# A change to a kernel

A Trainium2 kernel in Tile. Each change is traced through the code before it is run; then its result is given, and at the end why.

## The inputs

From the reference program:

~~~python
kernel_name = 'mk_prb_d1_jaxref_r4_6372e9'
_drawn_inputs = setup_inputs
def setup_inputs(seed: int=0):
    np.random.seed(seed)
    _w = jnp.asarray
    def _L0_attn_setup():
        import jax, jax.numpy as jnp
        import numpy as np
        EMBED_DIM = 256
        NUM_HEADS = 16
        HEAD_DIM = EMBED_DIM // NUM_HEADS
        NUM_FEATS = 64
        YAT_EPS = 0.1
        BATCH = 4
        SEQ = 1024
        def _spherical_features(x, projection):
            x_norm = x / (jnp.linalg.norm(x, axis=-1, keepdims=True) + 1e-08)
            proj = jnp.einsum('bhsd,hfd->bhsf', x_norm, projection)
            return jax.nn.relu(proj) + YAT_EPS
        key = jax.random.key(seed)
        ks = jax.random.split(key, 6)
        s = 1.0 / np.sqrt(EMBED_DIM)
        return {'x': jax.random.normal(ks[0], (BATCH, SEQ, EMBED_DIM), jnp.float32), 'Wq': jax.random.normal(ks[1], (EMBED_DIM, EMBED_DIM), jnp.float32) * s, 'bq': jnp.zeros((EMBED_DIM,), jnp.float32), 'Wk': jax.random.normal(ks[2], (EMBED_DIM, EMBED_DIM), jnp.float32) * s, 'bk': jnp.zeros((EMBED_DIM,), jnp.float32), 'Wv': jax.random.normal(ks[3], (EMBED_DIM, EMBED_DIM), jnp.float32) * s, 'bv': jnp.zeros((EMBED_DIM,), jnp.float32), 'Wo': jax.random.normal(ks[4], (EMBED_DIM, EMBED_DIM), jnp.float32) * s, 'bo': jnp.zeros((EMBED_DIM,), jnp.float32), 'projection': jax.random.normal(ks[5], (NUM_HEADS, NUM_FEATS, HEAD_DIM), jnp.float32)}
    _L0_attn_in = _L0_attn_setup()
    def _L0_ffn_setup():
        import jax, jax.numpy as jnp
        import numpy as np
        NUM_EXPERTS = 8
        TOP_K = 2
        CAP_RATIO = 1.25
        INIT_STD = 0.02
        key = jax.random.key(seed)
        k1, k2, k3, k4 = jax.random.split(key, 4)
        B, T, H, F = (4, 512, 256, 1024)
        x = jax.random.normal(k1, (B, T, H), jnp.float32)
        router_w = jax.random.normal(k2, (NUM_EXPERTS, H), jnp.float32) * INIT_STD
        w1 = jax.random.normal(k3, (NUM_EXPERTS, H, F), jnp.float32) * INIT_STD
        w2 = jax.random.normal(k4, (NUM_EXPERTS, F, H), jnp.float32) * INIT_STD
        return {'x': x, 'router_w': router_w, 'w1': w1, 'w2': w2}
    _L0_ffn_in = _L0_ffn_setup()
    _d = {'L0_attn_x': _L0_attn_in['x'], 'L0_attn_Wq': _L0_attn_in['Wq'], 'L0_attn_bq': _L0_attn_in['bq'], 'L0_attn_Wk': _L0_attn_in['Wk'], 'L0_attn_bk': _L0_attn_in['bk'], 'L0_attn_Wv': _L0_attn_in['Wv'], 'L0_attn_bv': _L0_attn_in['bv'], 'L0_attn_Wo': _L0_attn_in['Wo'], 'L0_attn_bo': _L0_attn_in['bo'], 'L0_attn_projection': _L0_attn_in['projection'], 'L0_ffn_router_w': _L0_ffn_in['router_w'], 'L0_ffn_w1': _L0_ffn_in['w1'], 'L0_ffn_w2': _L0_ffn_in['w2']}
    _x0 = _d['L0_attn_x']
    _d['L0_attn_x'] = jax.random.normal(jax.random.fold_in(jax.random.key(seed), 1), (8, 1024, 256), dtype=_x0.dtype)
    del _x0
    return _d
def setup_inputs(seed=0):
    import zlib
    import numpy as np
    out = dict(_drawn_inputs(seed))
    spreads = {'L0_attn_bq': (0.0, 0.8),
     'L0_attn_bk': (0.0, 0.8),
     'L0_attn_bv': (0.0, 0.1),
     'L0_attn_bo': (0.0, 0.1)}
    factors = {'L0_attn_Wq': 5.889, 'L0_attn_Wk': 5.289, 'L0_attn_Wv': 2.89, 'L0_attn_projection': 8.0}
    for name, (base, spread) in spreads.items():
        noise = np.random.default_rng([zlib.crc32(name.encode()), seed]).standard_normal(out[name].shape)
        drawn = base * np.exp(spread * noise) if base else spread * noise
        out[name] = jnp.asarray(drawn.astype(out[name].dtype))
    for name, factor in factors.items():
        out[name] = (out[name] * factor).astype(out[name].dtype)
    return out
~~~

## The kernel

This version passes the check below.

~~~python
from contextlib import ExitStack
import concourse.bass as bass
import concourse.tile as tile
from concourse.ap import dram_disjoint_views
from concourse import mybir
from concourse.engine_type import EngineType
from concourse.masks import make_identity
from concourse._compat import with_exitstack
F32 = mybir.dt.float32
F32R = mybir.dt.float32r
BF16 = mybir.dt.bfloat16
I32 = mybir.dt.int32
AF = mybir.ActivationFunctionType
ALU = mybir.AluOpType
AX = mybir.AxisListType
P = 128
B, S, D = 8, 1024, 256
NTOK = B * S
H, HD, NF = 16, 16, 64
E, FF = 8, 1024
CAP = int(1.25 * NTOK * 2 / E) + 1
TPE = -(-CAP // P)
SLOTS = TPE * P
TPH = 4
HB = NTOK // (TPH * P)
QKV_N = 3 * D + E
RT = 8
DUMP = 4 * P
NV1 = 9
NKP = 3
KACT = True
QDVE = False
NFC = FF // P
T1 = 16
DLY = (0.5, 1.5, 0.5)
OB = 1
SKEW = 2
SYNC = mybir.DependencyInfo(mybir.DependencyClass.Sync, mybir.DependencyReason.DATA)
@with_exitstack
def kernel_body(
    ctx: ExitStack,
    tc: tile.TileContext,
    x: bass.AP,
    xT: bass.AP,
    wf: bass.AP,
    bqk: bass.AP,
    bv: bass.AP,
    Wo: bass.AP,
    bo: bass.AP,
    proj: bass.AP,
    w1: bass.AP,
    w2: bass.AP,
    out: bass.AP,
):
    nc = tc.nc
    dram = ctx.enter_context(tc.tile_pool(name="dram", bufs=1, space=bass.MemoryType.DRAM))
    xn_d = dram.tile([NTOK + DUMP, D], F32, name="xn_d")
    tbl = dram.tile([E * SLOTS, 2], I32, name="tbl")
    const = ctx.enter_context(tc.tile_pool(name="const", bufs=1))
    ident = const.tile([P, P], F32, name="ident")
    make_identity(nc, ident)
    cnt_f = const.tile([P, E], F32, name="cnt_f")
    nc.vector.memset(cnt_f, 0.0)
    def split(dst_hi, dst_lo, src, neg=False, hi_eng=None):
        sc = -1.0 if neg else 1.0
        nc.scalar.mul(dst_hi, src, sc)
        if neg:
            nc.vector.scalar_tensor_tensor(
                dst_lo, src, -1.0, dst_hi.bitcast(F32), ALU.mult, ALU.subtract
            )
        else:
            nc.vector.tensor_tensor(dst_lo, src, dst_hi.bitcast(F32), ALU.subtract)
    psA = ctx.enter_context(tc.tile_pool(name="psA", bufs=2, space=bass.MemoryType.PSUM))
    psB = ctx.enter_context(tc.tile_pool(name="psB", bufs=5, space=bass.MemoryType.PSUM))
    psC = ctx.enter_context(tc.tile_pool(name="psC", bufs=1, space=bass.MemoryType.PSUM))
    nc.scalar.preload_act_table_set("natural_log_exp_and_others")
    tblv = dram_disjoint_views(tbl, 2 * RT)
    outv = dram_disjoint_views(out, 4)
    cstack = ctx.enter_context(ExitStack())
    astack = ctx.enter_context(ExitStack())
    cc = cstack.enter_context(tc.tile_pool(name="cc", bufs=1))
    keep = cstack.enter_context(tc.tile_pool(name="keep", bufs=6))
    ac = astack.enter_context(tc.tile_pool(name="ac", bufs=1, side="right"))
    wk = astack.enter_context(tc.tile_pool(name="wk", bufs=2, side="right"))
    def rsqrt(dst, v, n, tag):
        l = wk.tile([P, n], F32, tag=tag + "l", name="rs_l")
        nc.scalar.activation(l, v, AF.Ln)
        r = wk.tile([P, n], F32, tag=tag + "r", name="rs_r")
        nc.scalar.activation(r, l, AF.Exp, scale=-0.5)
        t = wk.tile([P, n], F32, tag=tag + "t", name="rs_t")
        nc.vector.tensor_tensor(t, r, r, ALU.mult)
        nc.vector.scalar_tensor_tensor(t, t, -0.5, v, ALU.mult, ALU.mult)
        nc.vector.scalar_tensor_tensor(dst, t, 1.5, r, ALU.add, ALU.mult)
    lns = {}
    def tiles(ap, hb):
        return ap[hb * TPH * P : (hb + 1) * TPH * P, :].rearrange("(t p) d -> p t d", p=P)
    def stage_l(hb):
        xt = wk.tile([P, TPH, D], F32, tag="xt", name="xt", bufs=3)
        nc.sync.dma_start(xt, tiles(x, hb))
        st = wk.tile([P, TPH, 6], F32, tag="st", name="st")
        mv = wk.tile([P, TPH, 2], F32, tag="mv", name="mv")
        for t in range(TPH):
            nc.vector.bn_stats(st[:, t, :], xt[:, t, :])
            nc.vector.bn_aggr(mv[:, t, :], st[:, t, :])
        ve = wk.tile([P, TPH], F32, tag="ve", name="ve")
        nc.vector.tensor_scalar(ve, mv[:, :, 1], 1e-5, None, ALU.add)
        rstd = keep.tile([P, TPH], F32, tag="rstd", name="rstd")
        rsqrt(rstd, ve, TPH, "ln")
        nmr = keep.tile([P, TPH], F32, tag="nmean", name="nmean")
        nc.vector.scalar_tensor_tensor(nmr, mv[:, :, 0], -1.0, rstd, ALU.mult, ALU.mult)
        lns[hb] = rstd, nmr
        yield 0.5
        for t in range(TPH):
            nc.scalar.activation(
                xt[:, t, :], xt[:, t, :], AF.Identity, bias=nmr[:, t : t + 1], scale=rstd[:, t : t + 1]
            )
        nc.sync.dma_start(tiles(xn_d, hb), xt)
        yield 0.5
    whi = ac.tile([P, 2, QKV_N], F32R, name="whi")
    wlo = ac.tile([P, 2, QKV_N], F32R, name="wlo")
    bbc = ac.tile([P, 2 * D], F32, name="bbc")
    ufull = ac.tile([P, P], BF16, name="ufull")
    ustr = ac.tile([P, P], BF16, name="ustr")
    wexp = ac.tile([P, RT, E], F32, name="wexp")
    v1s = [ac.tile([P, H, 32], F32, name=f"v1_{i}") for i in range(NV1)]
    kps = [ac.tile([P, H, NF + 1], F32, name=f"kp_{i}") for i in range(NKP)]
    wohi = cc.tile([P, 2, D], F32R, name="wohi")
    wolo = cc.tile([P, 2, D], F32R, name="wolo")
    bobc = cc.tile([P, D], F32, name="bobc")
    phi = cc.tile([P, 4, D], F32R, name="phi")
    plo = cc.tile([P, 4, D], F32R, name="plo")
    c01 = cc.tile([P, 1], F32, name="c01")
    nums = [cc.tile([P, 8, 32], F32, name=f"num_{i}") for i in range(2)]
    dens = [cc.tile([P, 8, 32], F32, name=f"den_{i}") for i in range(2)]
    qts = {}
    kvp = {}
    nds = {}
    lgs = {}
    ents = {}
    qks = {}
    def rows(hb, tp):
        xw = wk.tile([P, 2, 2 * P], F32, tag="xw", name="xw", bufs=2)
        xhi = wk.tile([P, 2, 2 * P], F32R, tag="xhi", name="xhi", bufs=3)
        xlo = wk.tile([P, 2, 2 * P], F32R, tag="xlo", name="xlo", bufs=2)
        r0 = (hb * TPH + 2 * tp) * P
        nc.sync.dma_start(xw, xT[:, r0 : r0 + 2 * P].rearrange("(k p) n -> p k n", p=P))
        split(xhi, xlo, xw)
        xts[hb, tp] = xhi, xlo
    xts = {}
    def stage_a(hb):
        if hb == 0:
            rows(0, 0)
        b, hh = divmod(hb, 2)
        rstd = lns[hb][0]
        qk = wk.tile([P, TPH, 2 * D], F32, tag="qk", name="qk", bufs=3)
        if hh == 0:
            lgs[b] = wk.tile([P, RT, E], F32, tag="lg", name="lg")
        lg = lgs[b]
        ss = wk.tile([P, TPH, 2 * H], F32, tag="ss", name="ss")
        for tp in range(TPH // 2):
            xhi, xlo = xts.pop((hb, tp))
            for i in range(2):
                if i == 1 and tp == 0:
                    rows(hb, 1)
                    yield 0.4
                if i == 0 and tp == 1 and hb + 1 < HB:
                    rows(hb + 1, 0)
                    yield 0.4
                t = 2 * tp + i
                pqk = psB.tile([P, 512], F32, tag="mm", name="pqk")
                pv = psB.tile([P, 512], F32, tag="mm", name="pv")
                n = 0
                for k in range(2):
                    for a, w in ((xhi, whi), (xhi, wlo), (xlo, whi)):
                        c = slice(i * P, (i + 1) * P)
                        nc.tensor.matmul(pqk, a[:, k, c], w[:, k, 0:512], start=n == 0, stop=n == 5)
                        nc.tensor.matmul(pv[:, : D + E], a[:, k, c], w[:, k, 512:], start=n == 0, stop=n == 5)
                        n += 1
                    yield 1.0
                r = rstd[:, t : t + 1]
                nc.vector.scalar_tensor_tensor(qk[:, t, :], pqk, r, bbc, ALU.mult, ALU.add)
                v1 = v1s[(hb * TPH + t) % NV1]
                nc.scalar.mul(v1[:, :, 0:HD], pv[:, :D].rearrange("p (h d) -> p h d", d=HD), r)
                nc.scalar.mul(lg[:, hh * TPH + t, :], pv[:, D : D + E], r)
                sq = wk.tile([P, 512], F32, tag="sq", name="sq")
                nc.scalar.activation(sq, qk[:, t, :], AF.Square)
                nc.vector.tensor_reduce(
                    ss[:, t, :], sq.rearrange("p (h d) -> p h d", d=HD), axis=AX.X, op=ALU.add
                )
        sv = ss.rearrange("p t h -> p (t h)")
        nc.vector.tensor_scalar(sv, sv, 1e-30, None, ALU.max)
        rs = wk.tile([P, TPH * 2 * H], F32, tag="rs", name="rs")
        rsqrt(rs, sv, TPH * 2 * H, "nm")
        rn = wk.tile([P, TPH, 2 * H], F32, tag="rn", name="rn")
        nv = rn.rearrange("p t h -> p (t h)")
        nc.scalar.activation(nv, rs, AF.Ln, scale=1e-8, bias=1.0)
        nc.scalar.activation(nv, nv, AF.Exp, scale=-1.0)
        nc.gpsimd.tensor_tensor(nv, nv, rs, ALU.mult)
        for g in (slice(H, 2 * H), slice(0, H)):
            for t in range(TPH):
                q3 = qk[:, t, :].rearrange("p (h d) -> p h d", d=HD)[:, g, :]
                nc.gpsimd.tensor_tensor(q3, q3, rn[:, t, g].unsqueeze(2).to_broadcast([P, H, HD]), ALU.mult)
        qks[hb] = qk
    with tc.tile_pool(name="ini", bufs=1) as ini:
        wst = ini.tile([P, 2, QKV_N], F32, name="wst")
        for k in range(2):
            nc.sync.dma_start(wst[:, k, :], wf[k * P : (k + 1) * P, :])
        one = ini.tile([P, P], F32, name="one")
        nc.vector.memset(one, 1.0 / D)
        rows(0, 0)
        l0 = stage_l(0)
        next(l0)
        for v1 in v1s:
            nc.gpsimd.memset(v1, 0.0)
            nc.gpsimd.memset(v1[:, :, 16:17], 1.0)
        for kp in kps:
            nc.gpsimd.memset(kp[:, :, NF : NF + 1], 1.0)
        for c in (slice(0, 512), slice(512, QKV_N)):
            n = c.stop - c.start
            pm = psB.tile([P, 512], F32, tag="mm", name="pm")
            for k in range(2):
                nc.tensor.matmul(pm[:, :n], one, wst[:, k, c], start=k == 0, stop=k == 1)
            for k in range(2):
                nc.vector.tensor_tensor(wst[:, k, c], wst[:, k, c], pm[:, :n], ALU.subtract)
                split(whi[:, k, c], wlo[:, k, c], wst[:, k, c])
        nc.sync.dma_start(bbc, bqk.partition_broadcast(P))
        for _ in l0:
            pass
        for _ in stage_l(1):
            pass
        for _ in stage_a(0):
            pass
        prs = ini.tile([P, 4, D], F32, name="prs")
        nc.sync.dma_start(prs, proj)
        split(phi, plo, prs)
        wost = ini.tile([P, 2, D], F32, name="wost")
        nc.sync.dma_start(wost, Wo.rearrange("(k p) n -> p k n", p=P))
        nc.sync.dma_start(bobc, bo.partition_broadcast(P))
        bvc = ini.tile([P, 2], F32, name="bvc")
        nc.sync.dma_start(bvc, bv.rearrange("(k p) -> p k", p=P), allow_slow_non_contiguous=True)
        nc.vector.memset(c01, 0.1)
        for i in range(2):
            nc.gpsimd.memset(nums[i], 0.0)
            nc.gpsimd.memset(dens[i], 0.0)
        nc.vector.memset(ufull, 1.0)
        nc.gpsimd.memset(ustr, 0.0)
        nc.gpsimd.affine_select(
            ustr, ustr, pattern=[[-1, P]], compare_op=ALU.is_ge, fill=1.0, base=0, channel_multiplier=1
        )
        wexp_i = ini.tile([P, RT, E], I32, name="wexp_i")
        nc.gpsimd.iota(wexp_i, pattern=[[0, RT], [-1, E]], base=E, channel_multiplier=0)
        nc.vector.tensor_copy(wexp, wexp_i)
        tinit = ini.tile([P, E, TPE, 2], I32, name="tinit")
        nc.gpsimd.memset(tinit, 0)
        for t in range(TPE):
            nc.gpsimd.iota(
                tinit[:, :, t, 0], pattern=[[0, E]], base=NTOK + t % 4 * P, channel_multiplier=1
            )
        nc.sync.dma_start(tbl.rearrange("(e p t) c -> p e t c", e=E, p=P), tinit)
        zrow = ini.tile([P, 4, D], F32, name="zrow")
        nc.gpsimd.memset(zrow, 0.0)
        for a in (xn_d, out):
            nc.sync.dma_start(a[NTOK : NTOK + DUMP, :].rearrange("(t p) d -> p t d", p=P), zrow)
        split(wohi, wolo, wost, neg=True)
        bvf = ini.tile([P, 2, P], F32, name="bvf")
        nc.vector.tensor_copy(bvf, bvc.unsqueeze(2).to_broadcast([P, 2, P]))
        pbv = psB.tile([P, 512], F32, tag="mm", name="pbv")
        for k in range(2):
            nc.tensor.matmul(pbv[:, :D], bvf[:, k, :], wost[:, k, :], start=k == 0, stop=k == 1)
        nc.vector.tensor_tensor(bobc, bobc, pbv[:, :D], ALU.add)
    wc = cstack.enter_context(tc.tile_pool(name="wc", bufs=2, reuse_waits="tile"))
    def stage_r(b):
        lg = lgs.pop(b)
        tok0 = b * RT * P
        N3 = [P, RT, E]
        def w3(name):
            return wk.tile(N3, F32, tag="r_" + name, name="r_" + name)
        def w2t(name):
            return wk.tile([P, RT], F32, tag="r_" + name, name="r_" + name)
        def bc(a):
            return a.unsqueeze(2).to_broadcast(N3)
        def pick(l, m, name):
            nc.vector.tensor_reduce(m, l, axis=AX.X, op=ALU.max)
            s = w3("s" + name)
            nc.vector.tensor_tensor(s, l, bc(m), ALU.is_equal)
            nc.vector.tensor_tensor(s, s, wexp, ALU.mult)
            iw = w2t("iw" + name)
            nc.vector.tensor_reduce(iw, s, axis=AX.X, op=ALU.max)
            oh = w3("oh" + name)
            nc.vector.tensor_tensor(oh, s, bc(iw), ALU.is_equal)
            return iw, oh
        m1, m2 = w2t("m1"), w2t("m2")
        iw1, oh1 = pick(lg, m1, "1")
        yield 1
        l2 = w3("l2")
        nc.vector.scalar_tensor_tensor(l2, oh1, -3.0e38, lg, ALU.mult, ALU.add)
        iw2, oh2 = pick(l2, m2, "2")
        yield 1
        ex = w3("ex")
        nc.vector.tensor_tensor(ex, lg, bc(m1), ALU.subtract)
        nc.scalar.activation(ex, ex, AF.Exp)
        se = w2t("se")
        nc.vector.tensor_reduce(se, ex, axis=AX.X, op=ALU.add)
        nc.vector.reciprocal(se, se)
        nc.vector.tensor_tensor(ex, ex, bc(se), ALU.mult)
        pr = wk.tile([P, 2, RT], F32, tag="r_pr", name="r_pr")
        tmp = w3("tmp")
        for i, oh in enumerate((oh1, oh2)):
            nc.vector.tensor_tensor(tmp, ex, oh, ALU.mult)
            nc.vector.tensor_reduce(pr[:, i, :], tmp, axis=AX.X, op=ALU.add)
        dn = w2t("dn")
        nc.vector.tensor_tensor(dn, pr[:, 0, :], pr[:, 1, :], ALU.add)
        nc.vector.reciprocal(dn, dn)
        ent = wk.tile([P, RT, 2, 2], I32, tag="r_ent", name="r_ent")
        nc.gpsimd.iota(ent[:, :, :, 0], pattern=[[P, RT], [0, 2]], base=tok0, channel_multiplier=1)
        for i in range(2):
            nc.vector.tensor_tensor(ent[:, :, i, 1].bitcast(F32), pr[:, i, :], dn, ALU.mult)
        yield 1
        am = wk.tile(N3, BF16, tag="r_am", name="r_am")
        nc.vector.tensor_tensor(am, oh1, oh2, ALU.add)
        pp = psA.tile([P, 512], F32, tag="tr", name="pp")
        W = (RT + 1) * E
        nc.tensor.matmul(pp[:, : RT * E], ustr, am.rearrange("p t e -> p (t e)"), start=True, stop=False, skip_group_check=True)
        for t in range(RT):
            n = RT - t
            nc.tensor.matmul(
                pp[:, (t + 1) * E : W].rearrange("p (n e) -> p n e", e=E),
                ufull,
                am[:, t : t + 1, :].to_broadcast([P, n, E]),
                start=False,
                stop=t == RT - 1,
                skip_group_check=True,
            )
        yield 1
        rk = w3("rk")
        nc.vector.tensor_tensor(
            rk,
            pp[:, : RT * E].rearrange("p (t e) -> p t e", e=E),
            cnt_f.unsqueeze(1).to_broadcast(N3),
            ALU.add,
        )
        nc.vector.tensor_tensor(cnt_f, cnt_f, pp[:, RT * E : W], ALU.add)
        rr = wk.tile([P, 2, RT], F32, tag="r_rr", name="r_rr")
        for i, oh in enumerate((oh1, oh2)):
            nc.vector.tensor_tensor(tmp, rk, oh, ALU.mult)
            nc.vector.tensor_reduce(rr[:, i, :], tmp, axis=AX.X, op=ALU.add)
        yield 1
        ri = wk.tile([P, 2, RT], I32, tag="r_ri", name="r_ri")
        nc.vector.tensor_copy(ri, rr)
        lo = wk.tile([P, 2, RT], I32, tag="r_lo", name="r_lo")
        nc.vector.tensor_scalar(lo, ri, P - 1, None, ALU.bitwise_and)
        nc.vector.tensor_scalar(ri, ri, 7, None, ALU.logical_shift_right)
        ad = wk.tile([P, 2, RT], F32, tag="r_ad", name="r_ad")
        nc.vector.scalar_tensor_tensor(ad, lo, float(TPE), ri, ALU.mult, ALU.add)
        for i, iw in enumerate((iw1, iw2)):
            nc.vector.scalar_tensor_tensor(ad[:, i, :], iw, -float(SLOTS), ad[:, i, :], ALU.mult, ALU.add)
        nc.vector.tensor_scalar(rr, rr, float(CAP), 65536.0, ALU.is_ge, ALU.mult)
        adr = wk.tile([P, 2, RT], I32, tag="r_adr", name="r_adr")
        nc.vector.scalar_tensor_tensor(adr, ad, float(E * SLOTS), rr, ALU.add, ALU.add)
        yield 1
        ents[b] = adr, ent
    def stage_t(b):
        adr, ent = ents.pop(b)
        for t in range(RT):
            for i in range(2):
                yield 0.5
                nc.gpsimd.indirect_dma_start(
                    tblv[2 * t + i][:, :],
                    bass.IndirectOffsetOnAxis(ap=adr[:, i, t : t + 1], axis=0),
                    ent[:, t, i, :],
                    None,
                    bounds_check=E * SLOTS - 1,
                    oob_is_err=False,
                )
                yield 0.5
    def stage_b(hb):
        b, hh = divmod(hb, 2)
        qk = qks.pop(hb)
        if hh == 0:
            kvp[b] = psC.tile([P, 4, NF + 1], F32, tag="kv", name="kv")
        kts = []
        qts[hb] = []
        def stacks(c):
            pt = psA.tile([P, TPH, P], F32, tag="tr", name="pqkt")
            for t in range(TPH):
                nc.tensor.transpose(pt[:, t, :], qk[:, t, c * P : (c + 1) * P], ident)
            for i in range(2):
                if c < 2:
                    s = wc.tile([P, TPH, P], F32R, tag="qt", name="qt", bufs=12)
                    qts[hb].append(s)
                else:
                    s = wk.tile([P, TPH, P], F32R, tag="kt", name="kt", bufs=5)
                    kts.append(s)
                hi, lo = slice(64 * i, 64 * i + 64), slice(64 - 64 * i, 128 - 64 * i)
                nc.scalar.copy(s[hi], pt[hi])
                nc.vector.tensor_tensor(s[lo], pt[hi], s[hi].bitcast(F32), ALU.subtract)
        def kv(t):
            v1 = v1s[(hb * TPH + t) % NV1]
            kp = kps[(hb * TPH + t) % NKP]
            tt = hh * TPH + t
            for g in range(4):
                for j in range(4):
                    h = 2 * (4 * (g // 2) + j) + g % 2
                    nc.tensor.matmul(
                        kvp[b][32 * j : 32 * j + 32, g, :],
                        v1[:, h, :],
                        kp[:, h, :],
                        start=tt == 0 and g == 0,
                        stop=tt == 7 and g == 3,
                        skip_group_check=True,
                    )
        stacks(2)
        yield 0.43
        stacks(3)
        yield 0.43 + DLY[2]
        for t in range(TPH):
            kp = kps[(hb * TPH + t) % NKP]
            for s2 in range(2):
                pf = psB.tile([P, 2, D], F32, tag="mm", name="pf")
                for i in range(2):
                    s = 2 * s2 + i
                    nc.tensor.matmul(pf[:, i, :], kts[s][:, t, :], phi[:, s, :], start=True, stop=False)
                    nc.tensor.matmul(pf[:, i, :], kts[s][:, t, :], plo[:, s, :], start=False, stop=True)
                dst = kp[:, 8 * s2 : 8 * s2 + 8, 0:NF]
                src = pf.rearrange("p i (h f) -> p (i h) f", f=NF)
                if s2 == 0 or KACT:
                    nc.scalar.activation(dst, src, AF.Relu)
                else:
                    nc.vector.tensor_scalar(dst, src, 0.0, None, ALU.max)
                yield 0.43
            if t > 0:
                kv(t - 1)
                yield 1.03
            if t in (0, 2):
                stacks(t // 2)
                yield 0.43
        kv(TPH - 1)
        if hh == 1:
            nds[b] = kv_done(b)
        yield 1.03
    def kv_done(b):
        num, den = nums[b % 2], dens[b % 2]
        kvc = wc.tile([P, 4], F32, tag="kvc", name="kvc")
        nc.vector.tensor_scalar(kvc, kvp[b][:, :, NF], 0.1, None, ALU.mult)
        kvs = wc.tile([P, 4, NF], F32, tag="kvs", name="kvs")
        nc.vector.tensor_tensor(kvs, kvp[b][:, :, 0:NF], kvc.unsqueeze(2).to_broadcast([P, 4, NF]), ALU.add)
        pt = psA.tile([P, 2, 4, 32], F32, tag="tr", name="ptk")
        for g in range(2):
            nc.tensor.transpose(
                pt[:, g].rearrange("p j m -> p (j m)"),
                kvs[:, 2 * g : 2 * g + 2, :].rearrange("p g f -> p (g f)"),
                ident,
            )
        for gg in range(2):
            r = slice(64 * gg, 64 * gg + 64)
            c = slice(16 * gg, 16 * gg + 16)
            for g in range(2):
                nc.vector.tensor_copy(num[r, 4 * g : 4 * g + 4, c], pt[r, g, :, 0:16])
                nc.vector.tensor_copy(
                    den[r, 4 * g : 4 * g + 4, c], pt[r, g, :, 16:17].to_broadcast([64, 4, 16])
                )
        return num, den
    def constants(b):
        num, den = nds[b]
        pc = psA.tile([P, 512], F32, tag="tr", name="pc")
        for p in range(8):
            j, c = p % 4, p // 4
            for i, m in enumerate((num, den)):
                nc.tensor.matmul(
                    pc[32 * j : 32 * j + 32, 2 * c + i : 2 * c + i + 1], m[:, p, :], c01, start=True, stop=True
                )
        cb = wc.tile([P, 4], F32, tag="cb", name="cb")
        nc.vector.tensor_copy(cb, pc[:, :4])
        nds[b] = num, den, cb
    def stage_c(hb):
        b, hh = divmod(hb, 2)
        num, den = nds[b][:2]
        xt = wc.tile([P, TPH, D], F32, tag="xs", name="xs")
        nc.sync.dma_start(xt, tiles(x, hb))
        rstd, nmr = lns.pop(hb)
        sc = wc.tile([P, TPH], F32, tag="sc", name="sc")
        nc.gpsimd.tensor_scalar(sc, rstd, 1.0, None, ALU.add)
        for t in range(TPH):
            nc.scalar.activation(
                xt[:, t, :], xt[:, t, :], AF.Identity, bias=nmr[:, t : t + 1], scale=sc[:, t : t + 1]
            )
        nc.gpsimd.tensor_tensor(xt, xt, bobc.unsqueeze(1).to_broadcast([P, TPH, D]), ALU.add)
        ohi = wc.tile([P, 2, 512], F32R, tag="ohi", name="ohi", bufs=1)
        olo = wc.tile([P, 2, 512], F32R, tag="olo", name="olo", bufs=1)
        for c in range(2):
            qps = []
            for j in range(4):
                p = 4 * c + j
                pf = psB.tile([P, 512], F32, tag="mm", name="pfq")
                s, q = divmod(p, 2)
                rhs = qts[hb][s].rearrange("p t n -> p (t n)")
                nc.tensor.matmul(pf, phi[:, s, q * P : (q + 1) * P], rhs, start=True, stop=False)
                nc.tensor.matmul(pf, plo[:, s, q * P : (q + 1) * P], rhs, start=False, stop=True)
                qp = wc.tile([P, 512], F32, tag="qp", name="qp", bufs=6)
                if j == 3 and QDVE:
                    nc.vector.tensor_scalar(qp, pf, 0.0, None, ALU.max)
                else:
                    nc.scalar.activation(qp, pf, AF.Relu)
                qps.append(qp)
                yield 0.43
                if hh == 0 and c == 0 and j == 1:
                    constants(b)
            if c == 0:
                cb = nds[b][2]
            yield DLY[0]
            pn = psB.tile([P, 512], F32, tag="mm", name="pn")
            pd = psB.tile([P, 512], F32, tag="mm", name="pd")
            for pso, m in ((pd, den), (pn, num)):
                for j in range(4):
                    nc.tensor.matmul(
                        pso[32 * j : 32 * j + 32, :], m[:, 4 * c + j, :], qps[j], start=True, stop=True
                    )
                yield 1.02
            dbias = cb[:, 2 * c + 1 : 2 * c + 2]
            rd = wc.tile([P, 512], F32, tag="rd", name="rd")
            nc.scalar.activation(rd, pd, AF.Ln, bias=dbias)
            nc.scalar.activation(rd, rd, AF.Exp, scale=-1.0)
            dd = wc.tile([P, 512], F32, tag="dd", name="dd")
            nc.vector.scalar_tensor_tensor(dd, pd, dbias, rd, ALU.add, ALU.mult)
            nc.vector.scalar_tensor_tensor(dd, dd, -2.0, rd, ALU.add, ALU.mult)
            nc.vector.scalar_tensor_tensor(dd, pn, cb[:, 2 * c : 2 * c + 1], dd, ALU.add, ALU.mult)
            split(ohi[:, c, :], olo[:, c, :], dd)
        qts.pop(hb)
        yield DLY[1]
        for tp in range(2):
            po = psB.tile([P, 2, D], F32, tag="mm", name="po")
            for i in range(2):
                t = 2 * tp + i
                n = 0
                for c in range(2):
                    for a, w in ((ohi, wohi), (ohi, wolo), (olo, wohi)):
                        nc.tensor.matmul(
                            po[:, i, :], a[:, c, t * P : (t + 1) * P], w[:, c, :], start=n == 0, stop=n == 5
                        )
                        n += 1
            ot = wc.tile([P, 2, D], F32, tag="ot", name="ot")
            nc.vector.tensor_tensor(ot, po, xt[:, 2 * tp : 2 * tp + 2, :], ALU.add)
            r0 = (hb * TPH + 2 * tp) * P
            nc.sync.dma_start(out[r0 : r0 + 2 * P, :].rearrange("(t p) d -> p t d", p=P), ot)
            yield 1.3
    COST = {"l": 1, "r": 6.1, "t": 16, "a": 8.8, "b": 9.4 + DLY[2], "c": 10.1 + DLY[0] * 2 + DLY[1]}
    def interleave(gens):
        live = [[0.0, COST[k], g] for k, g in gens]
        while live:
            live.sort(key=lambda z: z[0] / z[1])
            z = live[0]
            try:
                z[0] += next(z[2]) + 1e-3
            except StopIteration:
                live.pop(0)
    for i in range(-1, HB):
        gens = []
        if 2 <= i + 3 < HB:
            gens.append(("l", stage_l(i + 3)))
        if 0 <= i - 2:
            gens.append(("c", stage_c(i - 2)))
        if 0 <= i < HB:
            gens.append(("b", stage_b(i)))
        if 0 <= i + 2 < HB:
            gens.append(("a", stage_a(i + 2)))
        if 0 <= i and i % 2 == 0 and i < HB:
            gens.append(("r", stage_r(i // 2)))
        if i % 2 == 1 and i > 0:
            gens.append(("t", stage_t(i // 2)))
        interleave(gens)
    astack.close()
    def attention_end():
        for i in (HB - 2, HB - 1):
            for _ in stage_c(i):
                pass
        cstack.close()
    moe(ctx, tc, ident, xn_d, tbl, cnt_f, w1, w2, out, outv, split, psA, psB, psC, attention_end)
def moe(ctx, tc, ident, xn_d, tbl, cnt_f, w1, w2, out, outv, split, ps1, ps2, pstr, attention_end):
    nc = tc.nc
    mw = ctx.enter_context(tc.tile_pool(name="mw", bufs=2, side="right", reuse_waits="tile"))
    mk = ctx.enter_context(tc.tile_pool(name="mk", bufs=2, side="right", reuse_waits="tile"))
    m2 = []
    def load_weights(e):
        w1h = mw.tile([P, 2, FF], F32R, tag="w1h", name="w1h")
        w1l = mw.tile([P, 2, FF], F32R, tag="w1l", name="w1l")
        w2h = mw.tile([P, NFC, D], F32R, tag="w2h", name="w2h")
        w2l = mw.tile([P, NFC, D], F32R, tag="w2l", name="w2l")
        sl = mk.tile([P, TPE, 2], I32, tag="sl", name="sl", bufs=3)
        nc.sync.dma_start(sl, tbl[e * SLOTS : (e + 1) * SLOTS, :].rearrange("(p t) c -> p t c", p=P))
        def part(i):
            k, j = i % 4 // 2, i % 2
            st = mw.tile([P, 512], F32, tag="wst", name="wst", bufs=3)
            if i < 4:
                c = slice(512 * j, 512 * j + 512)
                nc.sync.dma_start(st, w1[e, k * P : (k + 1) * P, c])
                split(w1h[:, k, c], w1l[:, k, c], st)
            else:
                q = 2 * (2 * k + j)
                s3 = st.rearrange("p (c n) -> p c n", n=D)
                nc.sync.dma_start(s3, w2[e, q * P : (q + 2) * P, :].rearrange("(c p) n -> p c n", p=P))
                split(w2h[:, q : q + 2, :], w2l[:, q : q + 2, :], s3)
        return (w1h, w1l, w2h, w2l, sl), part
    def gather(sl, t0, nt):
        xg = mk.tile([P, 4, D], F32, tag="xg", name="xg", bufs=3)
        for t in range(nt):
            nc.gpsimd.indirect_dma_start(
                xg[:, t, :], None, xn_d[:, :], bass.IndirectOffsetOnAxis(ap=sl[:, t0 + t, 0:1], axis=0)
            )
        return xg
    def to_rows(xg, nt, k, x2=None):
        N = nt * P
        if x2 is None:
            xh = mk.tile([P, 2, 512], F32R, tag="xh", name="xh")
            xl = mk.tile([P, 2, 512], F32R, tag="xl", name="xl")
            x2 = xh, xl
        pt = pstr.tile([P, 512], F32, tag="kv", name="pt")
        for t in range(nt):
            nc.tensor.transpose(pt[:, t * P : (t + 1) * P], xg[:, t, k * P : (k + 1) * P], ident)
        split(x2[0][:, k, :N], x2[1][:, k, :N], pt[:, :N])
        return x2
    def layer1(wts, x2, N, f):
        w1h, w1l = wts[0], wts[1]
        xh, xl = x2
        ph = ps1.tile([P, 512], F32, tag="tr", name="ph")
        n = 0
        for k in range(2):
            for w, a in ((w1h, xh), (w1l, xh), (w1h, xl)):
                nc.tensor.matmul(ph[:, :N], w[:, k, f * P : (f + 1) * P], a[:, k, :N], start=n == 0, stop=n == 5)
                n += 1
        return ph
    def act(ph, N, tag="", bufs=4):
        h = mk.tile([P, 512], F32, tag="h", name="h", bufs=3)
        nc.scalar.activation(h[:, :N], ph[:, :N], AF.Silu)
        hh = (m2[0] if tag else mk).tile([P, 512], F32R, tag="hh" + tag, name="hh", bufs=bufs)
        hl = (m2[0] if tag else mk).tile([P, 512], F32R, tag="hl" + tag, name="hl", bufs=bufs)
        nc.vector.tensor_copy(hh[:, :N], h[:, :N])
        nc.vector.tensor_tensor(hl[:, :N], h[:, :N], hh[:, :N].bitcast(F32), ALU.subtract)
        return hh, hl
    def layer2(wts, py, h2, nt, f):
        w2h, w2l = wts[2], wts[3]
        hh, hl = h2
        for t in range(nt):
            c = slice(t * P, (t + 1) * P)
            o = py[t // 2][:, t % 2, :]
            first = f == 0 and t % 2 == 0
            last = f == NFC - 1 and (t % 2 == 1 or t == nt - 1)
            nc.tensor.matmul(o, hh[:, c], w2h[:, f, :], start=first, stop=False, skip_group_check=True)
            nc.tensor.matmul(o, hh[:, c], w2l[:, f, :], start=False, stop=False, skip_group_check=True)
            nc.tensor.matmul(o, hl[:, c], w2h[:, f, :], start=False, stop=last, skip_group_check=True)
    group = []
    def combine(sl, py, t0, nt, views=True):
        yo = m2[0].tile([P, 4, D], F32, tag="yo", name="yo")
        for t in range(nt):
            nc.vector.tensor_scalar(
                yo[:, t, :], py[t // 2][:, t % 2, :], sl[:, t0 + t, 1:2].bitcast(F32), None, ALU.mult
            )
        new = []
        for t in range(nt):
            ins = nc.gpsimd.indirect_dma_start(
                (outv[t] if views else out)[:, :],
                bass.IndirectOffsetOnAxis(ap=sl[:, t0 + t, 0:1], axis=0),
                yo[:, t, :],
                None,
                compute_op=ALU.add,
            )
            for old in group if views else ():
                tc.add_manual_dep(ins.ins, old.ins.name, SYNC, reason="rows of another expert")
            new.append(ins)
        group[:] = new
    def new_py(nt):
        return [ps2.tile([P, 2, D], F32, tag="mm", name="py") for i in range((nt + 1) // 2)]
    def weights_now(e):
        w, part = load_weights(e)
        for i in range(8):
            part(i)
        return w
    def over_rows(e):
        xg = gather(W[e][4], T1, 2)
        pt = pstr.tile([P, 2, 2 * P], F32, tag="kv", name="pto")
        for k in range(2):
            for t in range(2):
                nc.tensor.transpose(pt[:, k, t * P : (t + 1) * P], xg[:, t, k * P : (k + 1) * P], ident)
        xh = m2[0].tile([P, 2, 2 * P], F32R, tag="xoh", name="xoh", bufs=1)
        xl = m2[0].tile([P, 2, 2 * P], F32R, tag="xol", name="xol", bufs=1)
        split(xh, xl, pt)
        return xh, xl
    def over1(e, x2, i):
        xh, xl = x2
        w1h, w1l = W[e][0], W[e][1]
        phs = [ps1.tile([P, 2, 2 * P], F32, tag="tr", name="pho") for _ in range(OB)]
        for arm in tc.Switch({EngineType.PE: any_over[e]}, n=2):
            if arm == 0:
                for ph in phs:
                    nc.tensor.matmul(ph.rearrange("p j n -> p (j n)"), zb[:, :P], zb, start=True, stop=True)
            else:
                for b in range(OB):
                    for j in range(2):
                        f = 2 * (OB * i + b) + j
                        n = 0
                        for k in range(2):
                            for w, a in ((w1h, xh), (w1l, xh), (w1h, xl)):
                                nc.tensor.matmul(
                                    phs[b][:, j, :],
                                    w[:, k, f * P : (f + 1) * P],
                                    a[:, k, :],
                                    start=n == 0,
                                    stop=n == 5,
                                )
                                n += 1
        return [act(ph.rearrange("p j n -> p (j n)"), 512, "o", 4) for ph in phs]
    def over2(e, h2s):
        w2h, w2l = W[e][2], W[e][3]
        py = ps2.tile([P, 2, D], F32, tag="mm", name="pyo")
        for arm in tc.Switch({EngineType.PE: n_over[e]}, n=3):
            if arm < 2:
                nc.tensor.matmul(
                    py.rearrange("p t d -> p (t d)"), zb[:, :P], zb, start=True, stop=arm == 0, skip_group_check=True
                )
            for f in range(NFC if arm else 0):
                hh, hl = h2s[f // 2]
                for t in range(arm):
                    c = slice((f % 2 * 2 + t) * P, (f % 2 * 2 + t + 1) * P)
                    for n, (a, w) in enumerate(((hh, w2h), (hh, w2l), (hl, w2h))):
                        nc.tensor.matmul(
                            py[:, t, :],
                            a[:, c],
                            w[:, f, :],
                            start=arm == 2 and f == 0 and t == 0 and n == 0,
                            stop=f == NFC - 1 and t == arm - 1 and n == 2,
                            skip_group_check=True,
                        )
        combine(W[e][4], [py], T1, 2)
    W = {0: weights_now(0)}
    blocks = [(e, t0) for e in range(E) for t0 in range(0, T1, 4)]
    XG, X = {}, {}
    def prefetch(n):
        if n < len(blocks):
            e, t0 = blocks[n]
            XG[n] = gather(W[e][4], t0, 4)
    prefetch(0)
    prefetch(1)
    attention_end()
    m2.append(ctx.enter_context(tc.tile_pool(name="mk2", bufs=2, reuse_waits="tile")))
    X[0] = to_rows(XG[0], 4, 0)
    to_rows(XG[0], 4, 1, X[0])
    cnt_i = mk.tile([1, 2 * E + 1], I32, name="cnt_i", bufs=1)
    over = mk.tile([1, 3, E], F32, name="over", bufs=1)
    for i, lim in enumerate((T1 * P, (T1 + 1) * P)):
        nc.vector.tensor_scalar(over[:, i, :], cnt_f[0:1, :], float(lim), None, ALU.is_gt)
    nc.vector.tensor_tensor(over[:, 1, :], over[:, 0, :], over[:, 1, :], ALU.add)
    nc.vector.tensor_reduce(over[:, 2, 0:1], cnt_f[0:1, :], axis=AX.X, op=ALU.max)
    nc.vector.tensor_copy(cnt_i, over.rearrange("p a e -> p (a e)")[:, : 2 * E + 1])
    zb = mk.tile([P, 512], BF16, name="zb", bufs=1)
    nc.vector.memset(zb, 0.0)
    any_over, n_over = [], []
    for e in range(E):
        any_over.append(nc.tensor.value_load(cnt_i[0:1, e : e + 1], min_val=0, max_val=1))
        n_over.append(nc.tensor.value_load(cnt_i[0:1, E + e : E + e + 1], min_val=0, max_val=2))
    hs, pys = {}, {}
    def finish(v):
        n, f = divmod(v, NFC)
        e, t0 = blocks[n]
        if f == 0:
            pys[n] = new_py(4)
        layer2(W[e], pys[n], hs.pop(v), 4, f)
        if f == NFC - 1:
            combine(W[e][4], pys.pop(n), t0, 4)
    ho, xo = {}, {}
    for n, (e, t0) in enumerate(blocks):
        first, last = t0 == 0, t0 == T1 - 4
        if first and e + 1 < E:
            W[e + 1], part = load_weights(e + 1)
            todo = [(part, i) for i in range(8)]
        for f in range(NFC):
            u = n * NFC + f
            if f == 1:
                prefetch(n + 2)
            if last and f == 2:
                xo[e] = over_rows(e)
            if n + 1 < len(blocks):
                if f == 3:
                    X[n + 1] = to_rows(XG[n + 1], 4, 0)
                if f == 5:
                    to_rows(XG[n + 1], 4, 1, X[n + 1])
            if f % 2 == 0 and todo:
                p, i = todo.pop(0)
                p(i)
            hs[u] = act(layer1(W[e], X[n], 4 * P, f), 4 * P)
            if u >= SKEW:
                finish(u - SKEW)
            if first and e > 0 and f < 4 // OB:
                ho.setdefault(e - 1, []).extend(over1(e - 1, xo[e - 1], f))
            if first and e > 0 and f == 4 // OB + 1:
                over2(e - 1, ho.pop(e - 1))
    n = len(blocks) * NFC
    for v in range(n - SKEW, n):
        finish(v)
    for i in range(4 // OB):
        ho.setdefault(E - 1, []).extend(over1(E - 1, xo[E - 1], i))
    over2(E - 1, ho.pop(E - 1))
    most = nc.values_load(cnt_i[0:1, 2 * E : 2 * E + 1], min_val=0, max_val=NTOK)
    with tc.If(most > (T1 + 2) * P):
        nt = TPE - T1 - 2
        for e in range(E):
            w = weights_now(e)
            xg = gather(w[4], T1 + 2, nt)
            x2 = to_rows(xg, nt, 0)
            to_rows(xg, nt, 1, x2)
            py = new_py(nt)
            for f in range(NFC):
                layer2(w, py, act(layer1(w, x2, nt * P, f), nt * P), nt, f)
            combine(w[4], py, T1 + 2, nt, views=False)
def _layout(i):
    import numpy as _np
    x = _np.asarray(i["L0_attn_x"]).reshape(NTOK, D)
    pt = _np.asarray(i["L0_attn_projection"]).transpose(0, 2, 1)
    proj = _np.zeros((2, 4, HD, 4, 4, NF), pt.dtype)
    for h in range(H):
        proj[:, h % 4, :, h // 4, h % 4, :] = pt[h]
    return {
        "x": x,
        "xT": x.T,
        "wf": _np.concatenate(
            [_np.asarray(i["L0_attn_" + n]) for n in ("Wq", "Wk", "Wv")] + [_np.asarray(i["L0_ffn_router_w"]).T], axis=1
        ),
        "bqk": _np.concatenate([_np.asarray(i["L0_attn_bq"]), _np.asarray(i["L0_attn_bk"])]),
        "bv": i["L0_attn_bv"],
        "Wo": i["L0_attn_Wo"],
        "bo": i["L0_attn_bo"],
        "proj": proj.reshape(P, 4, D),
        "w1": i["L0_ffn_w1"],
        "w2": i["L0_ffn_w2"],
    }
_OUTS = [((NTOK + DUMP, D), "float32")]
def kernel(**inputs):
    import numpy as _np
    import concourse.bacc as _bacc
    import concourse.tile as _tile
    from concourse import mybir as _mybir
    from concourse.bass_utils import run_bass_kernel_spmd as _run
    nc = _bacc.Bacc("TRN2", target_bir_lowering=False, num_devices=1)
    arrays, args = {}, []
    for name, a in _layout(inputs).items():
        a = _np.ascontiguousarray(a)
        arrays[f"in_{name}_dram"] = a
        args.append(nc.dram_tensor(f"in_{name}_dram", a.shape, _mybir.dt.from_np(a.dtype), kind="ExternalInput").ap())
    for i, (shape, dtype) in enumerate(_OUTS):
        dt = _mybir.dt.from_np(_np.dtype(dtype))
        args.append(nc.dram_tensor(f"out_{i}_dram", shape, dt, kind="ExternalOutput").ap())
    with _tile.TileContext(nc) as tc:
        kernel_body(tc, *args)
    r = _run(nc, [arrays], core_ids=[0])
    return r.results[0]["out_0_dram"][:NTOK].reshape(B, S, D)
~~~

## The check

Each version is built for the chip and then run in the instruction-level simulator with its race detector on. The run must end, and the outputs must be finite and agree with the reference within bounds. A version can fail by a data race, a semaphore race, a deadlock, NaN or inf, wrong values, a read of memory that it has not written, or a refusal by the build. The simulator fills memory that was never written with NaN and refuses most reads of bytes that still belong to an earlier tile. Tile gives a tile its slot at its first write; tiles of one tag take their slots in the order in which the code first writes them, while other ready work may be reordered; a deadlock over slots is found when the kernel is built.

## Change 1, to the kernel above

~~~diff
--- before.py
+++ after.py
@@ -35,6 +35,8 @@
 DLY = (0.5, 1.5, 0.5)
 OB = 1
 SKEW = 2
+NPH = 1
+END = (4, 4)
 SYNC = mybir.DependencyInfo(mybir.DependencyClass.Sync, mybir.DependencyReason.DATA)
 @with_exitstack
 def kernel_body(
@@ -95,7 +97,7 @@
     def tiles(ap, hb):
         return ap[hb * TPH * P : (hb + 1) * TPH * P, :].rearrange("(t p) d -> p t d", p=P)
     def stage_l(hb):
-        xt = wk.tile([P, TPH, D], F32, tag="xt", name="xt", bufs=3)
+        xt = wk.tile([P, TPH, D], F32, tag="xt", name="xt", bufs=2)
         nc.sync.dma_start(xt, tiles(x, hb))
         st = wk.tile([P, TPH, 6], F32, tag="st", name="st")
         mv = wk.tile([P, TPH, 2], F32, tag="mv", name="mv")
@@ -140,7 +142,7 @@
     qks = {}
     def rows(hb, tp):
         xw = wk.tile([P, 2, 2 * P], F32, tag="xw", name="xw", bufs=2)
-        xhi = wk.tile([P, 2, 2 * P], F32R, tag="xhi", name="xhi", bufs=3)
+        xhi = wk.tile([P, 2, 2 * P], F32R, tag="xhi", name="xhi", bufs=2)
         xlo = wk.tile([P, 2, 2 * P], F32R, tag="xlo", name="xlo", bufs=2)
         r0 = (hb * TPH + 2 * tp) * P
         nc.sync.dma_start(xw, xT[:, r0 : r0 + 2 * P].rearrange("(k p) n -> p k n", p=P))
@@ -182,7 +184,7 @@
                 v1 = v1s[(hb * TPH + t) % NV1]
                 nc.scalar.mul(v1[:, :, 0:HD], pv[:, :D].rearrange("p (h d) -> p h d", d=HD), r)
                 nc.scalar.mul(lg[:, hh * TPH + t, :], pv[:, D : D + E], r)
-                sq = wk.tile([P, 512], F32, tag="sq", name="sq")
+                sq = wk.tile([P, 512], F32, tag="sq", name="sq", bufs=1)
                 nc.scalar.activation(sq, qk[:, t, :], AF.Square)
                 nc.vector.tensor_reduce(
                     ss[:, t, :], sq.rearrange("p (h d) -> p h d", d=HD), axis=AX.X, op=ALU.add
@@ -444,7 +446,8 @@
         nc.vector.tensor_scalar(kvc, kvp[b][:, :, NF], 0.1, None, ALU.mult)
         kvs = wc.tile([P, 4, NF], F32, tag="kvs", name="kvs")
         nc.vector.tensor_tensor(kvs, kvp[b][:, :, 0:NF], kvc.unsqueeze(2).to_broadcast([P, 4, NF]), ALU.add)
-        pt = psA.tile([P, 2, 4, 32], F32, tag="tr", name="ptk")
+        pool, tag = (psB, "mm") if b == B - 1 else (psA, "tr")
+        pt = pool.tile([P, 2, 4, 32], F32, tag=tag, name="ptk")
         for g in range(2):
             nc.tensor.transpose(
                 pt[:, g].rearrange("p j m -> p (j m)"),
@@ -462,7 +465,8 @@
         return num, den
     def constants(b):
         num, den = nds[b]
-        pc = psA.tile([P, 512], F32, tag="tr", name="pc")
+        pool, tag = (psB, "mm") if b == B - 1 else (psA, "tr")
+        pc = pool.tile([P, 512], F32, tag=tag, name="pc")
         for p in range(8):
             j, c = p % 4, p // 4
             for i, m in enumerate((num, den)):
@@ -485,8 +489,8 @@
                 xt[:, t, :], xt[:, t, :], AF.Identity, bias=nmr[:, t : t + 1], scale=sc[:, t : t + 1]
             )
         nc.gpsimd.tensor_tensor(xt, xt, bobc.unsqueeze(1).to_broadcast([P, TPH, D]), ALU.add)
-        ohi = wc.tile([P, 2, 512], F32R, tag="ohi", name="ohi", bufs=1)
-        olo = wc.tile([P, 2, 512], F32R, tag="olo", name="olo", bufs=1)
+        ohi = wc.tile([P, 2, 512], F32R, tag="ohi", name="ohi")
+        olo = wc.tile([P, 2, 512], F32R, tag="olo", name="olo")
         for c in range(2):
             qps = []
             for j in range(4):
@@ -569,10 +573,13 @@
             gens.append(("t", stage_t(i // 2)))
         interleave(gens)
     astack.close()
-    def attention_end():
-        for i in (HB - 2, HB - 1):
-            for _ in stage_c(i):
-                pass
+    def delayed(by, gen):
+        yield by
+        yield from gen
+    def attention_end(gen):
+        COST["d"] = COST["c"] + END[0]
+        COST["m"] = END[1] + 6
+        interleave([("c", stage_c(HB - 2)), ("d", delayed(END[0], stage_c(HB - 1))), ("m", delayed(END[1], gen))])
         cstack.close()
     moe(ctx, tc, ident, xn_d, tbl, cnt_f, w1, w2, out, outv, split, psA, psB, psC, attention_end)
 def moe(ctx, tc, ident, xn_d, tbl, cnt_f, w1, w2, out, outv, split, ps1, ps2, pstr, attention_end):
@@ -629,10 +636,10 @@
                 n += 1
         return ph
     def act(ph, N, tag="", bufs=4):
-        h = mk.tile([P, 512], F32, tag="h", name="h", bufs=3)
+        h = m2[0].tile([P, 512], F32, tag="h", name="h", bufs=3)
         nc.scalar.activation(h[:, :N], ph[:, :N], AF.Silu)
-        hh = (m2[0] if tag else mk).tile([P, 512], F32R, tag="hh" + tag, name="hh", bufs=bufs)
-        hl = (m2[0] if tag else mk).tile([P, 512], F32R, tag="hl" + tag, name="hl", bufs=bufs)
+        hh = m2[0].tile([P, 512], F32R, tag="hh" + tag, name="hh", bufs=bufs)
+        hl = m2[0].tile([P, 512], F32R, tag="hl" + tag, name="hl", bufs=bufs)
         nc.vector.tensor_copy(hh[:, :N], h[:, :N])
         nc.vector.tensor_tensor(hl[:, :N], h[:, :N], hh[:, :N].bitcast(F32), ALU.subtract)
         return hh, hl
@@ -739,10 +746,16 @@
             XG[n] = gather(W[e][4], t0, 4)
     prefetch(0)
     prefetch(1)
-    attention_end()
+    def begin():
+        for k in range(2):
+            X[0] = to_rows(XG[0], 4, k, X.get(0))
+            yield 1
+        for f in range(NPH):
+            PH[f] = layer1(W[0], X[0], 4 * P, f)
+            yield 2
+    PH = {}
+    attention_end(begin())
     m2.append(ctx.enter_context(tc.tile_pool(name="mk2", bufs=2, reuse_waits="tile")))
-    X[0] = to_rows(XG[0], 4, 0)
-    to_rows(XG[0], 4, 1, X[0])
     cnt_i = mk.tile([1, 2 * E + 1], I32, name="cnt_i", bufs=1)
     over = mk.tile([1, 3, E], F32, name="over", bufs=1)
     for i, lim in enumerate((T1 * P, (T1 + 1) * P)):
@@ -785,7 +798,7 @@
             if f % 2 == 0 and todo:
                 p, i = todo.pop(0)
                 p(i)
-            hs[u] = act(layer1(W[e], X[n], 4 * P, f), 4 * P)
+            hs[u] = act(PH.pop(u) if u in PH else layer1(W[e], X[n], 4 * P, f), 4 * P)
             if u >= SKEW:
                 finish(u - SKEW)
             if first and e > 0 and f < 4 // OB:
~~~

### Trace

1. Hunks in order.
 - New constants `NPH = 1`, `END = (4, 4)`.
 - wk tag "xt" goes 3 to 2 buffers, "xhi" 3 to 2, "sq" 2 to 1.
 - `ptk` and `pc` use psB "mm" instead of psA "tr" when `b == B - 1`, that is b = 7.
 - wc tags "ohi" and "olo" go 1 to 2 buffers.
 - `attention_end` now takes a generator and interleaves stage_c(14), stage_c(15) delayed by 4, and the generator delayed by 4.
 - `h`, `hh`, `hl` of `act` move from mk to `m2[0]`.
 - `begin()` does to_rows twice and one layer1 into `PH`. The main loop takes `PH.pop(u)` for u = 0.

2. Space. The main loop holds cc, keep and wc on the left and ac and wk on the right. wk loses xt 4*256*4 = 4096 bytes, xhi 2*256*4 = 2048 and sq 2048, together 8192. wc gains ohi 2*512*4 = 4096 and olo 4096, together 8192. The net change is 0. In attention_end, wc is 8 KiB larger, while mk loses h 3*2 KiB plus hh and hl 4*2 KiB each, which is 22 KiB. After `cstack.close()` those 22 KiB come back in mk2, so mk plus mk2 keeps its sum. No phase grows.

3. Does "xhi" with two slots jam? stage_a(0) calls rows(0,0) a second time, after the one in ini. The first copy has no reader beyond its own split, so it is released. `rows(hb, 1)` is then emitted at tp 0, i 1, with (hb,0) live: two. `rows(hb + 1, 0)` comes at tp 1, i 0. The last matmuls on (hb,0) belong to tp 0, i 1 and are already emitted, so (hb,1) and (hb+1,0) are live: two. The last hb, 15, skips the extra call. Two slots suffice, and "xlo" has the same lifetimes.

4. "xt" in stage_l: the load, bn_stats, in-place activation and store belong to one half batch. l0 is suspended once but drained before stage_l(1), and later only one "l" generator runs per trip. At most one is live in emission order. "sq" is written by the Square activation and read by the tensor_reduce straight after it, so one slot costs only overlap.

5. `ptk` for b = 7 is allocated in stage_b(15), at i = 15. The only partner using "mm" is stage_c(13), with at most pd and pn suspended. Slots used are 2 + 1 of 5. The 1 KiB-per-partition shape fits a bank. `pc` is written and copied to `cb` within one step of stage_c(14).

6. Names. `begin` reads `PH` only when it runs, and `PH = {}` precedes `attention_end(begin())`. On k = 0 `X.get(0)` is None, so to_rows makes xh and xl; on k = 1 it gets the same pair back. Neither to_rows nor layer1 touches `m2[0]`, which is still empty then. `act` first runs after `m2.append`. PH[0] uses f = 0 and W[0], exactly what u = 0 needs.

7. Interleaving needs numbers. COST c = 12.6, d = 16.6, m = 10. The stage_c steps are four pf steps at .43, .5, pd 1.02, pn 1.02, then the same again with the reads of c = 0 in its first step, then 1.5, 1.3, 1.3. The ratios at which steps start are:
 - c: pf at 0, .034, .068, .103; .137; pd .177; pn .258; reads plus pf .339, .373, .407, .441; .476; pd .515; pn .596; reads .677.
 - d: pf at .241, .267, .293, .319; .345; pd .375; pn .437; reads plus pf .498, .524, .550, .576; .602; pd .632; pn .694; reads .755.
 - m: to_rows .400 and .500, layer1 .600.

8. Is `cb` ready for d? `constants(7)` runs in c's third step, at .068. stage_c(15) reads `nds[b][2]` at .345. `num, den = nds[b][:2]` also works on the triple. Closed.

9. Could the five "mm" slots be exceeded? Only pd and pn live across yields. Two generators hold at most 4, plus one pf or po consumed in its own step, giving 5 of 5 in emission order. c's pd and pn are read at .339, before d's pd at .375, so the real overlap is smaller still.

10. "qp" has six slots, but each generator keeps four until its pn matmuls. At .319 d holds 4. c adds one at .339 (5), one at .373 (6) and a third at .407, which makes 7 while d's pn comes only at .437. Is this a deadlock? The Relu for that seventh qp waits for d's pn matmuls. These read d's four qps, already written, and need a "mm" slot. Live then are d's pd, c's pending pf and pn: 3 of 5. On PE only c's pf matmuls stand before them, and those do not need the qp. Nothing on ACT after the blocked Relu feeds them. The wait goes ACT to PE and ends.

11. The mirror case: c holds 4 qps from .441. d adds 5 and 6 at .498 and .524, then 7 and 8 at .550 and .576, before c's pn at .596. The two pending pfs of d, c's pd and c's pn make 4 "mm" tiles of 5. c's pn needs only c's qps, all with earlier Relus. PE order is pf, pf, pn with no need of the blocked Relus. It also resolves. Had one more pf been pending, five would still have fitted.

12. Does m close a loop? Its to_rows at .400 puts a transpose on PE and a split on ACT before c's blocked Relu. The second, at .500, has its split ahead of d's blocked Relu of .550. Its transpose waits only for the first split through the single "kv" slot. layer1 at .600 is after c's pn at .596. The "kv" slot itself was freed by kv_done(7) at i = 15. No loop.

13. Other wc tags: xs, sc, ohi and olo have one live per generator, two slots each. rd, dd and ot are written and consumed inside one step. stage_c(14) and stage_c(15) both read their own qts, 8 of 12. c's ohi is first written at .339, d's at .498, and each keeps its own slot.

14. psA "tr": PH[0] holds one slot until its act. `constants(7)` no longer asks for one, and layer1 of f = 1 takes the other. mk2's tiles wait for the attention pools' memory, and no stage_c work waits for act.

15. DRAM: every `out` store of stage_c is still emitted before the first `combine`, and the gathers of xn_d keep their place. Arithmetic is unchanged: the same operands and the same start and stop flags, in separate banks.

16. Weighing: the riskiest new access is the seventh "qp" first write while two stage_c generators overlap. It is closed because `self`-contained pn matmuls, `m[:, 4 * c + j, :], qps[j]`, need only written qps and a free "mm" slot. The remaining risk is how the scheduler treats such a blocked slot. The forecast is a pass.

Verdict before the run: it passes the check (chance of passing: 84 in 100).

### Result

The version passed the check.

## Why change 1 passed

A near version deadlocked:

~~~text
DeadlockException: Deadlock detected!
Tile sl_10722 (needed by I-10723, InstDMACopy from kernel.py::596) is waiting for a slot of tag 'sl' (without tag= or offset=, a tile's tag is its name) of pool 'mk' (bufs=3); all of that tag's slots are held by sl_8002, sl_8509, sl_9507.
Tile ohi_8131 (needed by I-8205, InstActivation from kernel.py::68) is waiting for a slot of tag 'ohi' (without tag= or offset=, a tile's tag is its name) of pool 'wc' (bufs=1); all of that tag's slots are held by ohi_8071.
[cut]
~~~

From that version to this one (the hunks that bear on the fault; 5 others are left out):

~~~diff
--- before.py
+++ after.py
@@ -490,6 +490,6 @@
             )
         nc.gpsimd.tensor_tensor(xt, xt, bobc.unsqueeze(1).to_broadcast([P, TPH, D]), ALU.add)
-        ohi = wc.tile([P, 2, 512], F32R, tag="ohi", name="ohi", bufs=1)
-        olo = wc.tile([P, 2, 512], F32R, tag="olo", name="olo", bufs=1)
+        ohi = wc.tile([P, 2, 512], F32R, tag="ohi", name="ohi")
+        olo = wc.tile([P, 2, 512], F32R, tag="olo", name="olo")
         for c in range(2):
             qps = []
~~~

The easiest place to break is `ohi`. `attention_end` now interleaves stage_c(14) with stage_c(15), and each keeps one `ohi` and one `olo` from its c = 0 split until its `po` matmuls.

With `END = (4, 4)`, stage_c(15) first writes its `ohi` at about .498. stage_c(14) writes the second half of its own only at .677, and its `po` matmuls come later. The lifetimes overlap, and `ohi = wc.tile([P, 2, 512], F32R, tag="ohi", name="ohi")` takes the pool's `bufs=2`, one slot per generator.

The near version kept `bufs=1`. Its message names this: `ohi_8131`, needed by activation I-8205, waits while `ohi_8071` holds the only slot. The `END` of the near version is not printed. Likely, the blocked split stands ahead of work that stage_c(14) needs before it can release `ohi_8071`. The message is cut, so the rest of the cycle is not printed. The `sl_10722` wait is likely downstream.

The rule comes from the message and the stated slot rule: a tile's first write needs a free slot of its tag. The 8192 bytes for the second slots come from `xt`, `xhi` and `sq`, whose fewer slots still cover their live tiles. No run shown is known to have one `ohi` slot with `END = (4, 4)`.

On a chip. No chip run of this version is shown, and a pass in the simulator leaves that open.

The trace in hindsight. Step 13 decided it: `ohi` and `olo` have "one live per generator, two slots each", with first writes at .339 and .498. Step 2's balance also recounts: minus 8192 and plus 8192 bytes. Step 16 ranked the seventh `qp` as the riskiest access, while the near run shows that the `ohi` slot count is what breaks. The pass settles the doubt in steps 10 and 11 about blocked `qp` slots, and the one in step 16 about how the scheduler treats them, for the build and the simulator. No left-out line was used.

To carry over. When a change interleaves two instances of a generator that used to run one after the other, check each tag held across yields: its slots must cover both instances at once, unless the held tiles are released without needing the blocked write, as with `qp` in steps 10 and 11; here `bufs=1` on `ohi` did not.
